# A change to a kernel

A Trainium2 kernel in raw Bass. Each change is traced through the code before it is run; then its result is given, and at the end why.

## The inputs

From the reference program:

~~~python
kernel_name = 'mk_prb_d1_jaxref_r4_5d60d1'
~~~

The reference program's inputs, by name, type and shape:

~~~text
L0_attn_x: float32 [2, 4096, 512]
L0_attn_W_to_kv: float32 [128, 512]
L0_attn_W_compress: float32 [64, 128]
L0_attn_ln_gamma: float32 [64]
L0_attn_ln_beta: float32 [64]
L0_attn_W_q_comp: float32 [64, 64]
L0_attn_W_kv_comp: float32 [128, 64]
L0_attn_W_comp2lat: float32 [128, 64]
L0_attn_W_out_res: float32 [512, 128]
L0_attn_b_out_res: float32 [512]
L0_ffn_router_w: float32 [16, 512]
L0_ffn_gate_w: float32 [16, 512, 256]
L0_ffn_up_w: float32 [16, 512, 256]
L0_ffn_down_w: float32 [16, 256, 512]
L0_ffn_shared_gate_w: float32 [512, 512]
L0_ffn_shared_up_w: float32 [512, 512]
L0_ffn_shared_down_w: float32 [512, 512]
~~~

## The kernel

This version passes the check below. Parts that the changes do not touch are left out, as marked.

~~~python
from contextlib import ExitStack
import math
import numpy as np
import concourse.bass as bass
from concourse import mybir
F32 = mybir.dt.float32
F32R = mybir.dt.float32r
BF16 = mybir.dt.bfloat16
I32 = mybir.dt.int32
ALU = mybir.AluOpType
ACT = mybir.ActivationFunctionType
AX = mybir.AxisListType
P = 128
B, T, D = 2, 4096, 512
# ... lines 15 to 20 stand in the diff
NG = N // GROUP
KD = D // P
FC = FS // P
RT = P
# ... lines 25 to 30 left out
QB = T // GROUP
# ... lines 32 to 34 left out
EH = EW // 2
CA = C + 1
def value(ap):
    return ap.bitcast(F32)
def parts(pe, dst, pairs, first=True, last=True):
    terms = [t for (sh, sl), (mh, ml) in pairs for t in ((sh, mh), (sh, ml), (sl, mh))]
    for i, (w, m) in enumerate(terms):
        mm = pe.matmul(dst, w, m, start=(first and i == 0), stop=(last and i == len(terms) - 1))
    return mm
def after(eng, sem, value):
    if isinstance(value, int) and value <= 0:
        return
# ... lines 47 to 53 stand in the diff
    v_d = nc.dram_tensor("v_scratch", (NG, P, GT * C), F32, kind="Internal").ap()
    base_d = nc.dram_tensor("base_scratch", (N, D), F32, kind="Internal").ap()
    ew_d = nc.dram_tensor("expert_parts", (E, P, 2, 2, EH), F32, kind="Internal").ap()
    xn_d = nc.dram_tensor("xn_scratch", (N, D), F32, kind="Internal").ap()
    list_d = nc.dram_tensor("token_list", (LIST, 2), I32, kind="Internal").ap()
    max_d = nc.dram_tensor("row_maxima", (NG * GT, P), F32, kind="Internal").ap()
    parts_d = nc.dram_tensor("expert_rows", (2 * N, D), F32, kind="Internal").ap()
    with ExitStack() as ctx:
        keep = lambda name, shape, dt: ctx.enter_context(nc.sbuf_tensor(name, shape, dt))
        ident = keep("ident", [P, P], F32)
        table = keep("table", [1, 2, NRT], I32)
        upto_tiles = keep("upto_tiles", [1, E], I32)
        ids_all = keep("ids_all", [P, NRT], I32)
        rows_all = keep("rows_all", [P, NRT], I32)
        w_tiles = keep("w_tiles", [P, NRT], F32)
        floor = nc.sbuf_base
        keep("shared_space", [P, 4 * 2 * EH + AHEAD * D], F32)
        def placed(name, shape, dt, words):
            return nc.alloc_sbuf_tensor_at(name, shape, dt, offset=floor + 4 * words)
        w = placed("w", [P, 2, 2, 2, EH], F32R, 0)
        rows = placed("rows", [P, AHEAD, D], F32, 8 * EH)
# ... lines 75 to 81 stand in the diff
        kh1 = keep("kh1", [P, N], F32R)
        vhl = keep("vhl", [P, NG, GT, 2 * C], F32R)
        mop = [keep(f"mo_{c}", [P, D], F32R) for c in "hl"]
        queries = [[keep(f"{name}_{i}", [P, GROUP], dt) for i in range(2)] for name, dt in (("qa", F32), ("qlm", F32R))]
        queries.insert(1, [keep(f"qh_{i}", [P, GROUP], F32R) for i in range(3)])
        masks = [keep(name, [P, P], BF16) for name in ("identb", "future")]
        base = [placed(f"base_{i}", [P, GT, D], F32, (4 * EH, 4 * EH + GT * D, 4 * EH + 2 * GT * D, 0)[i]) for i in range(4)]
        res = [keep(f"res_{i}", [P, D], F32) for i in range(2)]
        routed(nc, res, ew_d, xn_d, parts_d, ident, table, upto_tiles, ids_all, rows_all, w_tiles, q_d, k_d, v_d, max_d,
# ... lines 91 to 97 stand in the diff
    with ctx:
        sb = lambda name, shape, dt=F32: ctx.enter_context(nc.sbuf_tensor(name, shape, dt))
        ps = lambda name: ctx.enter_context(nc.psum_tensor(name, [P, 512], F32))
        sem = lambda name: ctx.enter_context(nc.semaphore(name))
        wgp, wup, wdp = [[sb(f"{w}_{c}", [P, KD, FS], F32R) for c in "hl"] for w in ("wg", "wu", "wd")]
# ... lines 103 to 109 stand in the diff
        upto = sb("upto", [P, E, E])
        powers = sb("powers", [P, 3, GT]); gap = [sb(f"gap_{i}", [P, GT]) for i in range(2)]; odds = sb("odds", [P, 2, GT])
        token = sb("token", [P, NG * GT, 2], I32)
        tok = [sb(f"tok_{i}", [P, GT, 2, 2], I32) for i in range(2)]
        ewp = [placed(f"ew_{c}", [P, EH], F32R, i * EH) for i, c in enumerate("hl")]
# ... lines 115 to 118 left out
        xT = [[placed(f"xT_0{c}", [P, KD, GROUP], F32R, 4 * EH + i * KD * GROUP) for i, c in enumerate("hl")],
              [sb(f"xT_1{c}", [P, KD, GROUP], F32R) for c in "hl"]]
        cs = [placed(f"cs_{i}", [P, 2, GROUP], F32, 8 * EH + 2 * i * GROUP) for i in range(2)]
        zeros = value(xT[1][1][:, :, :]).rearrange("p k t -> p (k t)")[:, 0:2 * LIST // P // 3]
        h = [sb(f"h_{c}", [P, FC, GROUP], F32R) for c in "hl"]
# ... lines 124 to 134 left out
        chs = sb("chs", [P, GROUP], F32R)
        t1, t2 = [placed(f"t{i + 1}", [P, GROUP], F32, 8 * EH + (4 + i) * GROUP) for i in range(2)]; chf = t1
        qks = [placed("qks_0", [P, GROUP], F32, 8 * EH - GROUP), sb("qks_1", [P, GROUP])]
# ... lines 138 to 141 left out
        half = sb("half", [P, 2, E]); spot = sb("spot", [P, 4, 2]); spoti = sb("spoti", [P, 2], I32)
        listed = xn4[:, 0, :].bitcast(I32).rearrange("p (c a b) -> p c a b", a=P, b=2); listf = xn4[:, 1, 0:2 * P].rearrange("p (c a) -> p c a", a=P)
        tile_p = sb("tile_p", [P, 2])
        tb = [ps("tb0"), ps("tb1")]
        lb, nb = ps("lb"), ps("nb")
# ... lines 147 to 151 left out
        mvc_done, rsc_done, cn_done = sem("mvc_done"), sem("rsc_done"), sem("cn_done")
        t_done, t_ev, l_done, mask_done = sem("t_done"), sem("t_ev"), sem("l_done"), sem("mask_done")
        lT_ev, lback_done, wqk_ev, ch_hi = sem("lT_ev"), sem("lback_done"), sem("wqk_ev"), sem("ch_hi")
        cT_done, ch_done, pos_done, pos_ev = sem("cT_done"), sem("ch_done"), sem("pos_done"), sem("pos_ev")
# ... lines 156 to 161 stand in the diff
        blank, gap_done, odds_chain, w_done = sem("blank"), sem("gap_done"), sem("odds_chain"), sem("w_done")
        sp_gate = sem("sp_gate")
        dve_gate, pe_gate, pool_gate = sem("dve_gate"), sem("pe_gate"), sem("pool_gate")
        st_xn, hi_done, split_done, ht_done, hh_done = sem("st_xn"), sem("hi_done"), sem("split_done"), sem("ht_done"), sem("hh_done")
        ew_in, ew_hi, ew_lo, ew_st = sem("ew_in"), sem("ew_hi"), sem("ew_lo"), sem("ew_st")
        te_done, weights_in = sem("te_done"), [sem(f"weights_in{i}") for i in range(3)]
        idx_done, listed_in, lf_done, li_done = sem("idx_done"), sem("listed_in"), sem("lf_done"), sem("li_done")
        cleared, t_hi, numbered = sem("cleared"), sem("t_hi"), sem("numbered")
# ... lines 170 to 176 stand in the diff
                 (upto[:, :, :], upto_in), (token[:, :, :], token_in)]
        CONSTS = 16 * len(loads)
        staged = (x4[1][:, :, :], xb4[1][:, :, :], xb4[0][:, :, :])
        x_g = x.rearrange("(g j p) d -> g p j d", j=GT, p=P)
# ... lines 181 to 202 left out
        def times(n, q):
            return 8 * (n - q)
        @block.sync
        def _(sp):
# ... lines 207 to 213 left out
            def load_cs(n, q):
                after(sp, qk_done, n - 1)
                hold(sp, sp_gate)
                sp.dma_start(cs[q][:, :, :], pick_g(rope_g, n)).then_inc(cs_in[q], 16)
            def first():
                load_x(0, 0)
                for dst, src in loads:
                    sp.dma_start(dst, src).then_inc(consts, 16)
                for i, (dst, src) in enumerate(zip(staged, (sh_gate, sh_up, sh_down))):
                    sp.dma_start(dst, src.rearrange("(k p) f -> p k f", p=P)).then_inc(weights_in[i], 16)
# ... lines 224 to 230 left out
            def load_ew(n, c):
# ... lines 232 to 234 left out
                for a, w in enumerate((gate_w, up_w)):
# ... lines 236 to 238 left out
            def store_ew(n, c):
                sp.wait_ge(ew_lo, 2 * n + c + 1)
                hold(sp, sp_gate)
                dst = ew_d[n] if isinstance(n, int) else ew_d[bass.ds(n, 1)].rearrange("o p a c f -> (o p) a c f")
                for a in range(2):
                    sp.dma_start(dst[:, a, c, :], value(ewp[a][:, :])).then_inc(ew_st, 16)
# ... lines 245 to 267 left out
                    hold(sp, sp_gate)
                    sp.dma_start(pick_g(base_g, s), xb4[1 - q][:, :, :]).then_inc(st_base[1 - q], 16)
            def store_qkv(n, q):
                sp.wait_ge(qk_done, n + 1)
# ... lines 272 to 284 stand in the diff
                sp.wait_ge(f_done, 4 * NG - 3)
                for a in range(2):
                    for c in range(2):
                        sp.dma_start(value(w[:, 1, a, c, :]), ew_d[0][:, a, c, :]).then_inc(w_in[0], 16)
            run(sp, first, step)
        @block.tensor
        def _(pe):
            def shared_gu(s, q, f):
# ... lines 293 to 302 left out
                for dst, w in ((g, wgp), (u, wup)):
                    mm = parts(pe, dst[:, :], [([a[:, k, f * P:(f + 1) * P] for a in w], [a[:, k, :] for a in xT[q]])
# ... lines 305 to 310 left out
                mm = parts(pe, gb[j][:, :], [([a[:, k, j * P:(j + 1) * P] for a in h], [a[:, k, :] for a in wdp])
                                             for k in range(*ks)], first=(ks[0] == 0), last=(ks[1] == FC))
                if ks[1] == FC:
                    mm.then_inc(d_done, 1)
# ... lines 315 to 322 stand in the diff
                    mm = pe.transpose(tb[1 - j % 2][:, k * P:(k + 1) * P], xn4[:, j, k * P:(k + 1) * P], ident[:, :])
                mm.then_inc(t_done, 1)
            def logits(n, q):
# ... lines 326 to 331 left out
            def logits_back(n):
                pe.wait_ge(lT_ev, n + 1)
                after(pe, qk_done, n)
                for j in range(GT):
                    mm = pe.transpose(nb[:, j * (C + E):(j + 1) * (C + E)], lT[:, j * P:(j + 1) * P], ident[0:C + E, 0:C + E])
                mm.then_inc(lback_done, 1)
            def turn_c(n):
                pe.wait_ge(cn_done, n + 1)
                hold(pe, pe_gate)
                for j in range(GT):
                    mm = pe.transpose(nb[:, j * P:(j + 1) * P], cn[:, j, :, :].rearrange("p a c -> p (a c)"), ident[:, :])
# ... lines 343 to 350 left out
                    mm = pe.matmul(lb[:, GT * E:(GT + 1) * E], ones[:, :], mask[:, i, :], start=(i == 0), stop=(i == GT - 1))
                mm.then_inc(pos_done, 1)
            def qkv(n):
# ... lines 354 to 363 stand in the diff
                    mm = pe.transpose(lb[0:1, c * HT:(c + 1) * HT], spot[0:HT, 0, c:c + 1], ident[0:HT, 0:HT])
                mm.then_inc(te_done, 1)
            def turn_numbers():
                pe.wait_ge(lf_done, 1)
                for c in range(2):
                    pe.transpose(nb[:, c * HT:(c + 1) * HT], listf[0:HT, c, :], ident[0:HT, 0:HT])
                    mm = pe.transpose(nb[:, NRT + c * HT:NRT + (c + 1) * HT], listed[0:HT, c, :, 1].bitcast(F32), ident[0:HT, 0:HT])
                mm.then_inc(li_done, 1)
            def first():
                pe.wait_ge(consts, CONSTS)
                for k in range(KD):
                    mm = pe.matmul(nb[:, k * C:(k + 1) * C], ht[:, k * P:(k + 1) * P], wcT[:, :], start=True, stop=True)
# ... lines 376 to 438 left out
        def _(act):
# ... lines 440 to 444 left out
            def hidden_high(s, f):
# ... lines 446 to 448 left out
                act.copy(h[0][:, f, :], ht[:, :]).then_inc(hh_done, 1)
            def expert_high(n, c):
                act.wait_ge(ew_in, 96 * n + 48 * c + 48)
                after(act, ew_st, 64 * n + 32 * c)
                act.copy(ewp[0][:, :], ew[:, :]).then_inc(ew_hi, 1)
# ... lines 454 to 456 left out
            def logits_out(n):
                act.wait_ge(l_done, n + 1)
                after(act, lback_done, n)
                act.copy(lT[:, :], lb[0:C + E, :]).then_inc(lT_ev, 1)
            def state_high(n):
                act.wait_ge(cT_done, n + 1)
                after(act, qkv_done, n)
                act.activation(chs[:, :], nb[:, :], ACT.Identity, scale=gam[:, 0:1], bias=bet[:, 0:1]).then_inc(ch_hi, 1)
            def weights_high():
# ... lines 466 to 471 stand in the diff
                         tb[1 - j % 2][:, :].rearrange("p (k t) -> p k t", k=KD)).then_inc(t_hi, 1)
            def first_step():
                weights_high()
                logits_out(0)
                expert_high(0, 0)
                silu(0, 0)
                hidden_high(0, 0)
                state_high(0)
# ... lines 480 to 485 stand in the diff
                silu(0, 2)
                hidden_high(0, 2)
                logits_out(1)
                expert_high(1, 0)
                silu(0, 3)
# ... lines 491 to 496 stand in the diff
                if known(n, 0):
                    return first_step()
                if known(n, 1):
# ... lines 500 to 511 left out
                    expert_high(n, 1)
                if s is not None:
                    silu(s, 3)
                if n is not None:
# ... lines 516 to 521 stand in the diff
            run(act, first, step)
        @block.vector
        def _(dve):
            LINKS = 17
            def linked(n, k):
                dve.wait_ge(chain, n * LINKS + k)
            def norm_sums(n, q):
                dve.wait_ge(x_in[q], times(n, q) + 16)
# ... lines 530 to 537 left out
            def norm(n, q):
# ... lines 539 to 541 left out
                for j in range(GT):
                    i = dve.tensor_scalar(xn4[:, j, :], x4[q][:, j, :], mvx[:, j, 0:1], rsx[:, j:j + 1],
                                          ALU.subtract, ALU.mult)
                i.then_inc(xn_done, 1)
            def compressed(n):
                dve.wait_ge(lback_done, n + 1)
                dve.tensor_copy(lc[:, :, :], nb[:, 0:GT * (C + E)].rearrange("p (j c) -> p j c", j=GT)).then_inc(chain, 1)
# ... lines 549 to 557 left out
            def choose(n):
# ... lines 559 to 561 left out
                for c in range(2):
# ... lines 563 to 568 left out
                    dve.tensor_tensor(pb[:, :, :], eq[:, :, :], rev, ALU.mult).then_inc(chain, 1)
# ... lines 570 to 574 left out
                    if c == 0:
                        dve.scalar_tensor_tensor(out=rest[:, :, :], in0=oh[:, 0, :, :], scalar=-BIG, in1=lg,
                                                 op0=ALU.mult, op1=ALU.add).then_inc(chain, 1)
                        linked(n, 8)
            def mask_and_gap(n, q):
# ... lines 580 to 582 left out
                dve.tensor_tensor(gap[q][:, :], top[:, 1, :], top[:, 0, :], ALU.subtract).then_inc(gap_done, 1)
            def normed(n):
                dve.wait_ge(rsc_done, n + 1)
                for j in range(GT):
                    i = dve.tensor_scalar(cn[:, j, :, :], lc[:, j, 0:C].unsqueeze(1).broadcast_to([P, 2, C]),
                                          mvc[:, j, 0:1], rsc[:, j:j + 1], ALU.subtract, ALU.mult)
                i.then_inc(cn_done, 1)
            def scaled(n):
                dve.wait_ge(ch_hi, n + 1)
                dve.tensor_scalar(chf[:, :], nb[:, :], gam[:, 0:1], bet[:, 0:1], ALU.mult, ALU.add).then_inc(chain, 1)
            def state_low(n):
                linked(n, 14)
                dve.tensor_tensor(chs[C:P, :], chf[C:P, :], value(chs[C:P, :]), ALU.subtract).then_inc(ch_done, 1)
            def slots(n, q):
# ... lines 597 to 601 left out
                for c in range(2):
                    i = dve.tensor_tensor(pk[:, c, :, :], oh[:, c, :, :], pb[:, :, :], ALU.mult)
# ... lines 604 to 609 left out
                after(dve, scattered[q], times(n, q) * 8)
                at = slice(n * GT, (n + 1) * GT) if isinstance(n, int) else bass.ds(n * GT, GT)
                dve.tensor_copy(tok[q][:, :, :, 0], token[:, at, :])
                dve.tensor_copy(slot[q][:, :, :], slotf[:, :, :]).then_inc(slot_done, 1)
            def roped(n, q):
# ... lines 615 to 622 stand in the diff
                dve.tensor_tensor(qks[q][:, :], t1[:, :], t2[:, :], ALU.add).then_inc(qk_done, 1)
            def hidden(s, f):
                t = 4 * s + f
                dve.wait_ge(sg_done, t + 1)
                after(dve, h_done, t)
                dve.tensor_tensor(ht[:, :], gb[2 * (f % 2) + 1][:, :], sg[f % 2][:, :], ALU.mult).then_inc(ht_done, 1)
            def hidden_low(s, f):
                dve.wait_ge(hh_done, 4 * s + f + 1)
                dve.tensor_tensor(h[1][:, f, :], ht[:, :], value(h[0][:, f, :]), ALU.subtract).then_inc(h_done, 1)
            def turned_low(n, q, j):
# ... lines 633 to 635 left out
                cols = slice(j * P, (j + 1) * P)
                dve.tensor_tensor(xT[q][1][:, :, cols], tb[1 - j % 2][:, :].rearrange("p (k t) -> p k t", k=KD),
                                  value(xT[q][0][:, :, cols]), ALU.subtract).then_inc(t_ev, 1)
            def expert_low(n, c):
                dve.wait_ge(ew_hi, 2 * n + c + 1)
                dve.tensor_tensor(ewp[1][:, :], ew[:, :], value(ewp[0][:, :]), ALU.subtract).then_inc(ew_lo, 1)
# ... lines 642 to 646 left out
            def first():
# ... lines 648 to 651 left out
                for i, number in enumerate((-0.5, -1.0, math.e)):
# ... lines 653 to 660 left out
                dve.wait_ge(wc_done, 1)
                dve.tensor_copy(wcr[:, :, 0:C], nb[:, 0:KD * C].rearrange("p (k c) -> p k c", k=KD)).then_inc(wc_ev, 1)
                dve.wait_ge(wc_ev, 1)
                dve.tensor_copy(wcrp[0][:, :, :], wcr[:, :, :]).then_inc(wc_ev, 1)
# ... lines 665 to 673 stand in the diff
                high, low = (wgp, wup, wdp)[i]
                dve.wait_ge(hi_done, i + 1)
                dve.tensor_tensor(low[:, :, :], staged[i], value(high[:, :, :]), ALU.subtract).then_inc(split_done, 1)
            links = [NG * LINKS]
# ... lines 678 to 681 left out
            def count_tiles():
                dve.wait_ge(xb_done, NG)
                dve.wait_ge(pos_ev, NG)
                link(dve.tensor_tensor(cnt[:, 0, :], carry[:, :], rt[:, GT, :], ALU.subtract))
# ... lines 686 to 691 left out
                link(dve.tensor_tensor(tri_b, upto[:, :, :], tiles_b(P, E), ALU.mult))
                link(dve.tensor_reduce(cnt[:, 3, :], tri_b, AX.X, ALU.add))
                link(dve.tensor_tensor(cnt[:, 4, :], cnt[:, 3, :], cnt[:, 2, :], ALU.subtract))
            def find_spots():
                wide = lambda ap: ap.unsqueeze(1).broadcast_to([P, 2, E])
                link(dve.tensor_tensor(half[:, :, :], tile_p[:, :].unsqueeze(2).broadcast_to([P, 2, E]), wide(cnt[:, 3, :]), ALU.is_ge))
                link(dve.tensor_reduce(spot[:, 0, :], half[:, :, :], AX.X, ALU.add))
                link(dve.tensor_tensor(half[:, :, :], half[:, :, :], wide(cnt[:, 2, :]), ALU.mult))
                link(dve.tensor_reduce(spot[:, 1, :], half[:, :, :], AX.X, ALU.add))
                link(dve.tensor_tensor(spot[:, 2, :], tile_p[:, :], spot[:, 1, :], ALU.subtract))
                link(dve.scalar_tensor_tensor(out=spot[:, 3, :], in0=spot[:, 0, :], scalar=float(REGION // RT),
                                              in1=spot[:, 2, :], op0=ALU.mult, op1=ALU.add))
# ... lines 704 to 714 left out
            def numbers_of_tiles():
                dve.wait_ge(li_done, 1)
                link(dve.tensor_copy(ids_all[:, :], nb[:, 0:NRT]))
                dve.tensor_scalar(rows_all[:, :], ids_all[:, :], N - 1, None, ALU.bitwise_and).then_inc(numbered, 1)
                link(dve.tensor_copy(w_tiles[:, :], nb[:, NRT:2 * NRT]))
            def first_step():
# ... lines 721 to 731 left out
                state_low(0)
                expert_low(0, 0)
                norm(1, 1)
                hidden(0, 1)
                hidden_low(0, 1)
                roped(0, 0)
                expert_low(0, 1)
                for j in range(GT):
                    turned_low(1, 1, j)
                    if j == 1:
                        slots(0, 0)
            def second_step():
                hidden(0, 2)
                hidden_low(0, 2)
# ... lines 746 to 755 left out
                state_low(1)
                expert_low(1, 1)
                for j in range(GT):
                    added(0, 0, j)
                    if j == 0:
                        roped(1, 1)
                    turned_low(2, 0, j)
                    if j == 1:
                        slots(1, 1)
            def step(s, n, q):
                if known(n, 0):
                    return first_step()
                if known(n, 1):
                    return second_step()
# ... lines 770 to 808 left out
                if n is not None:
                    roped(n, q)
                for j in range(GT):
                    if more:
                        turned_low(n + 1, 1 - q, j)
                    if s is not None:
                        added(s, 1 - q, j)
                    if j == 1 and n is not None:
                        slots(n, q)
            run(dve, first, step)
        @block.gpsimd
        def _(pool):
            def root(n, per, mv, rs, waited, done):
                pool.wait_ge(waited, n + 1)
# ... lines 823 to 826 left out
            def biased(s, n, q):
# ... lines 828 to 832 left out
                after(pool, st_base[q], times(n, q))
# ... lines 834 to 837 left out
            def weighted(n, q):
                first_w, second_w = (tok[q][:, :, c, 1].bitcast(F32) for c in range(2))
                pool.wait_ge(gap_done, n + 1)
                after(pool, scattered[q], times(n, q) * 8)
# ... lines 842 to 849 left out
                pool.tensor_tensor(second_w, odds[:, 0, :], first_w, ALU.mult).then_inc(w_done, 1)
# ... lines 851 to 853 left out
            def step(s, n, q):
# ... lines 855 to 867 left out
                for j in range(GT):
                    for c in range(2):
                        pool.indirect_dma_start(list_d[:, :], bass.IndirectOffsetOnAxis(ap=slot[q][:, j, c:c + 1], axis=0),
# ... lines 871 to 876 left out
            for c in range(2):
                pool.indirect_dma_start(listed[0:HT, c, :, :].rearrange("p a b -> p (a b)"), None, list_d.rearrange("(r c) o -> r (c o)", c=P),
                                        bass.IndirectOffsetOnAxis(ap=spoti[0:HT, c:c + 1], axis=0)).then_inc(listed_in, 16)
            pool.wait_ge(listed_in, 32)
            pool.wait_ge(qk_done, NG)
            pool.wait_ge(numbered, 1)
            for t in range(AHEAD):
                pool.indirect_dma_start(rows[:, t, :], None, xn_d[:, :],
                                        bass.IndirectOffsetOnAxis(ap=rows_all[:, t:t + 1], axis=0)).then_inc(rows_in[t], 16)
ORDER = [b * QB + m for b in range(B) for i in range(QB // 2) for m in (QB - 1 - i, i)]
# ... lines 887 to 892 left out
def routed(nc, res, ew_d, xn_d, parts_d, ident, table, upto_tiles, ids_all, rows_all, w_tiles, q_d, k_d, v_d, max_d,
           khl, kh1, vhl, mop, queries, masks, w_kv, w_c2l, w_outT, tri_in, w_vT, gamma, beta, fold_in,
           w, rows, rows_in, w_in, stored, st_base, base_d, base, base_in):
    with ExitStack() as ctx:
        sb = lambda name, shape, dt=F32: ctx.enter_context(nc.sbuf_tensor(name, shape, dt))
        ps = lambda name: ctx.enter_context(nc.psum_tensor(name, [P, 512], F32))
        sem = lambda name: ctx.enter_context(nc.semaphore(name))
        pair = lambda name: [sem(name + "0"), sem(name + "1")]
        FK = FE // P
        rT = [[sb(f"rT_{i}{c}", [P, KD, RT], F32R) for c in "hl"] for i in range(2)]
        hT = [[sb(f"hT_{i}{c}", [P, FK, RT], F32R) for c in "hl"] for i in range(2)]
# ... lines 904 to 913 left out
        tb, gu, mb = [[ps(f"e{n}{i}") for i in range(2)] for n in ("tb", "gu", "mb")]
# ... lines 915 to 947 left out
        def _(sp):
            def load(e, q, at):
                if at is not None:
                    done = sp.value_load(upto_tiles[0:1, at], min_val=1, max_val=NRT + 1)
# ... lines 952 to 954 left out
                for a in range(2):
                    for c in range(2):
                        sp.dma_start(value(w[:, 1 - q, a, c, :]), src[:, a, c, :]).then_inc(w_in[q], 16)
# ... lines 958 to 976 left out
        def _(pe):
# ... lines 978 to 988 left out
            def turn(t):
                for k in range(KD):
                    mm = pe.transpose(tb[t % 2][:, k * P:(k + 1) * P], rows[:, t % AHEAD, k * P:(k + 1) * P], ident[:, :])
# ... lines 992 to 1018 left out
            def max_scores(g, t):
# ... lines 1020 to 1023 left out
                key = n // QB * T + c * GROUP
# ... lines 1025 to 1080 left out
        def _(act):
            def turned(t):
                act.wait_ge(t_done, t + 1)
                after(act, gu_done, t - 1)
                act.copy(rT[t % 2][0][:, :, :], tb[t % 2][:, :].rearrange("p (k t) -> p k t", k=KD)).then_inc(t_hi, 1)
# ... lines 1086 to 1089 left out
            def hidden_turned(t):
                act.wait_ge(hb_done, t + 1)
                after(act, d_done, t - 1)
                act.copy(hT[t % 2][0][:, :, :], hb[:, 0:FE].rearrange("p (k t) -> p k t", k=FK)).then_inc(hT_hi, 1)
# ... lines 1094 to 1097 left out
            def load_block(n):
                q, at = n % 2, slice(n * GROUP, (n + 1) * GROUP)
# ... lines 1100 to 1102 left out
                for half in (slice(0, C), slice(C, P)):
                    act.dma_start(ka[q][half, :], k_d[:, at]).then_inc(qkv_in[q], 16)
                    act.dma_start(qa[q][half, :], q_d[:, at]).then_inc(qkv_in[q], 16)
                act.dma_start(va[q][:, :, :].rearrange("p j c -> p (j c)"), v_d[n]).then_inc(qkv_in[q], 16)
            def split_high(n, which):
                q, at = n % 2, slice(n * GROUP, (n + 1) * GROUP)
# ... lines 1109 to 1112 left out
                dst, src = ((khl[:, at], ka[q][:, :]), (qh[n % 3][:, :], qa[q][:, :]), (kh1[0:C, at], ka[q][0:C, :]),
                            (vhl[:, n, :, 0:C], va[q][:, :, :]))[which]
                act.copy(dst, src).then_inc(highs, 1)
            def load_folds():
                act.wait_ge(highs, 4 * NG)
                act.wait_ge(k_low, NG)
                for dst, src in ((wz, w_kv), (wo, w_outT), (wc[:, :], w_c2l), (wv[:, :], w_vT), (gam[:, :], gamma),
                                 (bet[:, :], beta), (fold[:, 0, :], fold_in)):
                    act.dma_start(dst, src).then_inc(const_in, 16)
            def folded(step):
                act.wait_ge(mo_done, step + 1)
                if step == 0:
                    act.copy(mo, mb[1][0:C, :]).then_inc(mo_ev, 1)
                elif step == 1:
                    act.copy(fold2[:, :], mb[1][0:C, 0:P]).then_inc(mo_ev, 1)
                else:
                    act.copy(mo2, mb[1][:, :])
                    act.copy(mop[0][:, :], mb[1][:, :]).then_inc(mo_ev, 1)
            def load_queries(k):
                at = slice(ORDER[k] * GROUP, (ORDER[k] + 1) * GROUP)
                for half in (slice(0, C), slice(C, P)):
                    act.dma_start(qa[k][half, :], q_d[:, at]).then_inc(q_in, 16)
                act.dma_start(value(qlm[k][C:C + 1, :]), max_d.rearrange("(g j) p -> g (j p)", j=GT)[ORDER[k]:ORDER[k] + 1, :]
# ... lines 1136 to 1139 left out
            for t in range(TILES):
# ... lines 1141 to 1165 left out
                if t == LAST_SLOT + 2:
                    act.wait_ge(lowt_done, 1)
                    act.copy(turned_max[:, :], mb[0][0:NG * GT, 0:P]).then_inc(lowt_ev, 1)
                    act.wait_ge(lowt_ev, 1)
                    act.dma_start(max_d[:, :], value(turned_max[:, :])).then_inc(max_st, 16)
            act.wait_ge(q_in, 96)
            act.wait_ge(m_done, FIRST_MAX[NG])
            for k in range(2):
                act.copy(qh[k][:, :], qa[k][:, :]).then_inc(q_split, 1)
            downed(TILES - 1)
        @block.vector
        def _(dve):
            def turned(t):
                dve.wait_ge(t_hi, t + 1)
                dve.tensor_tensor(rT[t % 2][1][:, :, :], tb[t % 2][:, :].rearrange("p (k t) -> p k t", k=KD),
                                  value(rT[t % 2][0][:, :, :]), ALU.subtract).then_inc(t_lo, 1)
            def hidden(t):
                dve.wait_ge(sg_done, t + 1)
                after(dve, hb_done, t - 1)
                dve.tensor_tensor(h[t % 2][:, :], gu[t % 2][:, FE:2 * FE], sg[t % 2][:, :], ALU.mult).then_inc(h_done, 1)
            def hidden_turned(t):
                dve.wait_ge(hT_hi, t + 1)
                dve.tensor_tensor(hT[t % 2][1][:, :, :], hb[:, 0:FE].rearrange("p (k t) -> p k t", k=FK),
                                  value(hT[t % 2][0][:, :, :]), ALU.subtract).then_inc(hT_lo, 1)
            def split_low(n, which):
                q, at = n % 2, slice(n * GROUP, (n + 1) * GROUP)
                if which == 0:
                    dve.wait_ge(highs, 4 * n + 1)
                    dve.tensor_tensor(khl[C:P, at], ka[q][C:P, :], value(khl[C:P, at]), ALU.subtract).then_inc(k_low, 1)
                if which == 3:
                    dve.wait_ge(highs, 4 * n + 4)
                    dve.tensor_tensor(vhl[:, n, :, C:2 * C], va[q][:, :, :], value(vhl[:, n, :, 0:C]),
                                      ALU.subtract).then_inc(v_low, 1)
# ... lines 1199 to 1208 left out
            def fold_inputs():
                dve.wait_ge(const_in, CONSTS)
                dve.tensor_tensor(wz, wz, wo, ALU.add).then_inc(sum_w, 1)
                dve.tensor_scalar(fold[:, 0, :], fold[:, 0, :], gam[:, 0:1], None, ALU.mult).then_inc(fold_ev, 1)
# ... lines 1213 to 1216 left out
            def folded_low():
                dve.wait_ge(mo_ev, 3)
                dve.tensor_tensor(mop[1][:, :], mo2, value(mop[0][:, :]), ALU.subtract).then_inc(mo_ev, 1)
            for q in range(2):
                i = dve.memset(value(qlm[q][C:P, :]), 0.0)
# ... lines 1222 to 1246 left out
            for k in range(2):
                dve.wait_ge(q_split, k + 1)
                dve.tensor_tensor(qlm[k][0:C, :], qa[k][0:C, :], value(qh[k][0:C, :]), ALU.subtract)
        @block.gpsimd
        def _(pool):
            def gather(t):
                after(pool, t_done, t - AHEAD + 1)
                pool.indirect_dma_start(rows[:, t % AHEAD, :], None, xn_d[:, :],
                                        bass.IndirectOffsetOnAxis(ap=rows_all[:, t:t + 1], axis=0)).then_inc(rows_in[t % AHEAD], 16)
            def scatter(t):
                pool.wait_ge(d_ev, t + 2)
                pool.indirect_dma_start(parts_d[:, :], bass.IndirectOffsetOnAxis(ap=ids_all[:, t:t + 1], axis=0),
                                        res[t % 2][:, :], None, bounds_check=2 * N - 1, oob_is_err=False
                                        ).then_inc(stored[t % 2], 16)
            for t in range(TILES):
# ... lines 1262 to 1266 left out
                at = slice(n * GROUP, (n + 1) * GROUP)
                if n < NG and part == 0:
                    pool.memset(value(kh1[C:P, at]), 0.0).then_inc(blank, 1)
                if n < NG and part == 4:
                    pool.wait_ge(blank, 2 * n + 1)
                    pool.memset(value(kh1[C:C + 1, at]), 1.0).then_inc(blank, 1)
            scatter(TILES - 1)
            pool.wait_ge(blank, 2 * NG)
def attend(nc, q_d, max_d, base_d, parts_d, out, ident, khl, kh1, vhl, mop, queries, masks, stored, base, base_in, placed):
    with ExitStack() as ctx:
        sb = lambda name, shape, dt=F32: ctx.enter_context(nc.sbuf_tensor(name, shape, dt))
        ps = lambda name, banks=1: ctx.enter_context(nc.psum_tensor(name, [P, 512 * banks], F32))
        sem = lambda name: ctx.enter_context(nc.semaphore(name))
        NE, NP, NQ, NB = 2, 4, 3, 4
# ... lines 1281 to 1287 left out
        prp = [[placed(f"pr_{i}{c}", [P, 2 * GROUP], F32R, 4 * EH - (4 - 2 * i - a) * 2 * GROUP) for a, c in enumerate("hl")]
               for i in range(2)]
        prp += [[sb(f"pr_{i}{c}", [P, 2 * GROUP], F32R) for c in "hl"] for i in range(2, NP)]
        oT = [[placed(f"oT_{i}{c}", [P, GROUP], F32R, 8 * EH + (2 * i + a) * GROUP) for a, c in enumerate("hl")] for i in range(2)]
# ... lines 1292 to 1305 left out
        def spread(n, lo, hi):
# ... lines 1307 to 1309 left out
            at = lambda rows, late: [(lo + (hi - lo) * (i + late) / len(rows), row) for i, row in enumerate(rows)]
            return at(wide, 0.0) + at(narrow, 0.5) if wide else at(narrow, 0.5)
# ... lines 1312 to 1314 left out
        rank = {n: k for k, n in enumerate(ORDER)}
        group_steps = [[i for i, row in enumerate(steps) if row[0] == n] for n in ORDER]
# ... lines 1317 to 1326 left out
        def span(i):
            n, kb, count = steps[i]
            off = max(0, kb - GT * (n % QB)) * P
            return slice(off, GROUP * count)
        block = ctx.enter_context(nc.Block())
        @block.sync
        def _(sp):
            def load_queries(k):
                q, at = k % NQ, slice(ORDER[k] * GROUP, (ORDER[k] + 1) * GROUP)
# ... lines 1336 to 1339 left out
                for half in (slice(0, C), slice(C, P)):
                    sp.dma_start(qa[q][half, :], q_d[:, at]).then_inc(q_in[q], 16)
                sp.dma_start(value(qlm[q][C:C + 1, :]), rows_of_max[ORDER[k]:ORDER[k] + 1, :]).then_inc(q_in[q], 16)
# ... lines 1343 to 1363 left out
        def _(pe):
            def scores(i):
# ... lines 1366 to 1370 left out
                at, to, own = n // QB * T + kb * P, span(i).start, kb - GT * (n % QB)
                for c in range(count):
                    dst, key = sc[i % 2][:, c * GROUP + to:(c + 1) * GROUP], slice(at + c * P, at + (c + 1) * P)
                    pe.matmul(dst, khl[:, key], qh[k % NQ][:, to:GROUP], start=True, stop=False)
                    mm = pe.matmul(dst, kh1[:, key], qlm[k % NQ][:, to:GROUP], start=False, stop=own < 0)
# ... lines 1376 to 1378 left out
            def outputs(i):
# ... lines 1380 to 1386 left out
                for c in range(count):
                    b, at = n // QB * QB + (kb + c) // GT, slice(c * GROUP + to, (c + 1) * GROUP)
                    for a in range(2):
                        mm = pe.matmul(ob[k % 2][:, to:GROUP], vhl[:, b, (kb + c) % GT, :], prp[i % NP][a][:, at],
# ... lines 1391 to 1412 left out
        def _(act):
            def queries_high(k):
# ... lines 1415 to 1418 left out
                act.copy(qh[q][:, :], qa[q][:, :]).then_inc(q_high, 1)
            def exps(i):
# ... lines 1421 to 1423 left out
                for dst in (ex[i % NE], prp[i % NP][0]):
                    e = act.activation(dst[:, span(i)], sc[i % 2][:, span(i)], ACT.Exp, scale=SCALE)
                e.then_inc(e_done, 1)
            def output_high(k):
                act.wait_ge(pv_done, final[k] + 1)
                after(act, p_done, GT * (k - 1))
                act.copy(oT[k % 2][0][:, :], ob[k % 2][:, :]).then_inc(o_hi, 1)
# ... lines 1431 to 1438 left out
        def _(dve):
            def queries_low(k):
                q = k % NQ
                dve.wait_ge(q_high, k - 1)
                dve.tensor_tensor(qlm[q][0:C, :], qa[q][0:C, :], value(qh[q][0:C, :]), ALU.subtract).then_inc(q_low, 1)
            def make_low(i):
                dve.wait_ge(e_done, i + 1)
                after(dve, pv_done, i - NP + 1)
                dve.tensor_tensor(prp[i % NP][1][:, span(i)], ex[i % NE][:, span(i)], value(prp[i % NP][0][:, span(i)]),
                                  ALU.subtract).then_inc(low_done, 1)
            def output_low(k):
                dve.wait_ge(o_hi, k + 1)
                dve.tensor_tensor(oT[k % 2][1][:, :], ob[k % 2][:, :], value(oT[k % 2][0][:, :]), ALU.subtract).then_inc(o_ev, 1)
            def combine(k, j):
# ... lines 1453 to 1459 left out
                dve.scalar_tensor_tensor(out=row, in0=pj[j % 2][:, :], scalar=lr[k % 2][:, 2 * j:2 * j + 1], in1=row,
                                         op0=ALU.mult, op1=ALU.add).then_inc(p_ev, 1)
            dve.tensor_copy(last[:, :], ident[:, C - 1:C + 1]).then_inc(ready, 1)
            dve.memset(value(qlm[2][C:P, :]), 0.0).then_inc(blank, 1)
# ... lines 1464 to 1487 left out
                add_rows(k, 1)
def rope_tables():
    f = np.float32
# ... lines 1491 to 1499 stand in the diff
    f = np.float32
    i = np.arange(P)
    tri = np.stack([(i[:, None] < i[None, :]).astype(f), np.where(i[None, :] > i[:, None], f(NEG), f(0)).astype(f)])
    rev = np.tile((E - np.arange(E)).astype(f), (P, GT, 1))
    start = np.tile((np.arange(E) * REGION).astype(f), (P, 1, 1))
    upto = (np.arange(E)[None, :] <= np.arange(E)[:, None]).astype(f)
    upto = np.tile(upto, (P, 1, 1))
    token = np.arange(2 * N, dtype=np.int32).reshape(2, NG * GT, P).transpose(2, 1, 0)
    tile_p = (np.arange(P)[:, None] + np.array([0, NRT // 2])[None, :]).astype(f)
    fold = np.eye(C, dtype=f)
    fold[C - 1, :] = -1
    fold[:, C - 1] = 0
    return np.eye(P, dtype=f), tri, np.concatenate([rev, start], axis=1), upto, token, tile_p, fold
def kernel(**inputs):
    import concourse.bacc as bacc
    from concourse.bass_utils import run_bass_kernel_spmd
# ... lines 1516 to 1527 stand in the diff
        "sh_down": a["L0_ffn_shared_down_w"], "rope": rope_tables(), "ident_in": ident, "tri_in": tri,
        "route_in": route, "upto_in": upto, "token_in": token, "tile_p_in": tile_p,
        "fold_in": fold,
    }
    arrays = {name: np.ascontiguousarray(v) for name, v in arrays.items()}
# ... lines 1533 to 1535 left out
    out = nc.dram_tensor("out", (B, T, D), F32, kind="ExternalOutput").ap()
    build(nc, **args, out=out)
    r = run_bass_kernel_spmd(nc, [arrays], core_ids=[0])
    return r.results[0]["out"]
~~~

## The check

Each version is built for the chip and then run in the instruction-level simulator with its race detector on. The run must end, and the outputs must be finite and agree with the reference within bounds. A version can fail by a data race, a semaphore race, a deadlock, NaN or inf, wrong values, a read of memory that it has not written, or a refusal by the build. The simulator fills memory that was never written with NaN and refuses most reads of bytes that still belong to an earlier tile. The race detector takes semaphore waits and drains, with what follows from them, as order. Queue order serves between TensorE's matmuls and transposes, except in the row-tile case below; on another engine it does not order a compute instruction's write after an earlier compute instruction's read, whatever the distance. It also counts as data races, when nothing orders them, two engines on one PSUM bank and 32-partition quadrant, reads included; two matmuls from different row tiles of one tiling mode into one bank and quadrant; and two Pool instructions in which different Q7 cores both read or both write the same 16 partitions, the cores being counted from each operand's start partition. A wait on an engine's compute instruction covers its earlier compute instructions. Most reads of SBUF or PSUM bytes last written under another tensor's name are refused, padding included.

## Change 1, to the kernel above

~~~diff
--- before.py
+++ after.py
@@ -15,6 +15,7 @@
 N = B * T
 E, FE, FS = 16, 256, 512
 C = 64
+R = C // 2
 LAT = 128
 GT = 4
 GROUP = GT * P
@@ -47,7 +48,7 @@
     eng.wait_ge(sem, value)
 def hold(eng, gate):
     eng.sem_inc(gate, 1)
-def build(nc, x, w_kv, w_compT, gamma, beta, w_qk, w_qk_swap, w_vT, w_c2l, w_outT, b_out, routerT,
+def build(nc, x, w_kv, w_compT, gamma, beta, w_qk, w_vT, w_c2l, w_outT, b_out, routerT,
           gate_w, up_w, down_w, sh_gate, sh_up, sh_down, rope, ident_in, tri_in, route_in, upto_in, token_in, tile_p_in, fold_in, out):
     q_d = nc.dram_tensor("q_scratch", (C, N), F32, kind="Internal").ap()
     k_d = nc.dram_tensor("k_scratch", (C, N), F32, kind="Internal").ap()
@@ -75,7 +76,7 @@
         sems = lambda name, count: [ctx.enter_context(nc.semaphore(f"{name}{i}")) for i in range(count)]
         rows_in, base_in = sems("rows_in", AHEAD), sems("base_in", 4)
         w_in, st_base, stored = sems("w_in", 2), sems("st_base", 2), sems("rstored", 2)
-        prepare(nc, x, w_kv, w_compT, gamma, beta, w_qk, w_qk_swap, w_vT, b_out, routerT, sh_gate, sh_up,
+        prepare(nc, x, w_kv, w_compT, gamma, beta, w_qk, w_vT, b_out, routerT, sh_gate, sh_up,
                 sh_down, rope, ident_in, tri_in, route_in, upto_in, token_in, tile_p_in, q_d, k_d, v_d, base_d, xn_d, list_d,
                 ident, table, upto_tiles, ids_all, rows_all, w_tiles, ew_d, gate_w, up_w, down_w, w, rows, rows_in, w_in, st_base, placed)
         khl = keep("khl", [P, N], F32R)
@@ -91,7 +92,7 @@
                khl, kh1, vhl, mop, queries, masks, w_kv, w_c2l, w_outT, tri_in, w_vT, gamma, beta, fold_in,
                w, rows, rows_in, w_in, stored, st_base, base_d, base, base_in)
         attend(nc, q_d, max_d, base_d, parts_d, out, ident, khl, kh1, vhl, mop, queries, masks, stored, base, base_in, placed)
-def prepare(nc, x, w_kv, w_compT, gamma, beta, w_qk, w_qk_swap, w_vT, b_out, routerT, sh_gate, sh_up,
+def prepare(nc, x, w_kv, w_compT, gamma, beta, w_qk, w_vT, b_out, routerT, sh_gate, sh_up,
             sh_down, rope, ident_in, tri_in, route_in, upto_in, token_in, tile_p_in, q_d, k_d, v_d, base_d, xn_d, list_d,
             ident, table, upto_tiles, ids_all, rows_all, w_tiles, ew_d, gate_w, up_w, down_w, w, rows, rows_in, w_in, st_base, placed):
     ctx = ExitStack()
@@ -103,7 +104,7 @@
         wcr = sb("wcr", [P, KD, C + E])
         wcrp = [sb(f"wcr_{c}", [P, KD, C + E], F32R) for c in "hl"]
         wcT = sb("wcT", [P, C])
-        wqk = sb("wqk", [P, 2, 2 * C]); wqkp = [sb(f"wqk_{c}", [P, 2, 2 * C], F32R) for c in "hl"]
+        wqk = sb("wqk", [P, 2 * C]); wqkp = [sb(f"wqk_{c}", [P, 2 * C], F32R) for c in "hl"]
         gam = sb("gam", [P, 1]); bet = sb("bet", [P, 1]); bias = sb("bias", [P, D])
         tri = sb("tri", [P, 2, P]); before = sb("before", [P, P], BF16); ones = sb("ones", [P, P], BF16)
         rt = sb("rt", [P, 5, E])
@@ -156,6 +157,7 @@
         qkv_done, qk_done, v_done, slot_done = sem("qkv_done"), sem("qk_done"), sem("v_done"), sem("slot_done")
         f_done, sg_done, h_done = sem("f_done"), sem("sg_done"), sem("h_done")
         d_done, d_ev = sem("d_done"), sem("d_ev")
+        swap_done, straight = sem("swap_done"), sem("straight")
         scattered = [sem("scattered0"), sem("scattered1")]
         st_qkv = [sem("st_qkv0"), sem("st_qkv1")]
         rope_done, cs_in, x_chain = sem("rope_done"), [sem("cs_in0"), sem("cs_in1")], sem("x_chain")
@@ -170,7 +172,7 @@
         loads = [(ident[:, :], ident_in), (ht[:, :], w_kv), (wcT[:, :], w_compT),
                  (wcr[:, :, C:C + E], routerT.rearrange("(k p) e -> p k e", p=P)),
                  (tri[:, :, :], tri_in.rearrange("a p c -> p a c")), (rt[:, :, :], route_in),
-                 *((wqk[h:h + C, i, :], w) for h in (0, C) for i, w in enumerate((w_qk, w_qk_swap))),
+                 *((wqk[h:h + C, :], w_qk) for h in (0, C)),
                  *((gam[h:h + C, :], gamma) for h in (0, C)), *((bet[h:h + C, :], beta) for h in (0, C)),
                  (bias[:, :], b_out.partition_broadcast(P)),
                  (tile_p[:, :], tile_p_in),
@@ -272,13 +274,15 @@
                 sp.wait_ge(v_done, n + 1)
                 hold(sp, sp_gate)
                 cols = slice(n * GROUP, (n + 1) * GROUP) if isinstance(n, int) else bass.ds(n * GROUP, GROUP)
-                sp.dma_start(q_d[:, cols], qks[q][0:C, :]).then_inc(st_qkv[q], 16)
-                sp.dma_start(k_d[:, cols], qks[q][C:2 * C, :]).then_inc(st_qkv[q], 16)
+                for half in range(2):
+                    rows_d, at = slice(half * R, half * R + R), 2 * half * R
+                    sp.dma_start(q_d[rows_d, cols], qks[q][at:at + R, :]).then_inc(st_qkv[q], 16)
+                    sp.dma_start(k_d[rows_d, cols], qks[q][at + R:at + 2 * R, :]).then_inc(st_qkv[q], 16)
                 vdst = v_d[n] if isinstance(n, int) else v_d[bass.ds(n, 1)].rearrange("o p c -> (o p) c")
                 sp.dma_start(vdst, vs[q][:, :, :].rearrange("p j c -> p (j c)")).then_inc(st_qkv[q], 16)
             def first_expert():
                 for q in range(2):
-                    sp.wait_ge(st_qkv[q], 48 * NG // 2)
+                    sp.wait_ge(st_qkv[q], 80 * NG // 2)
                 sp.wait_ge(st_xn, 16 * NG)
                 sp.wait_ge(ew_lo, 2 * NG)
                 sp.wait_ge(ew_st, 64 * NG)
@@ -315,8 +319,6 @@
             def turn(n, j):
                 if j == 0:
                     pe.wait_ge(xn_done, n + 1)
-                if j == 1:
-                    after(pe, rope_done, n)
                 if j > 1:
                     pe.wait_ge(t_ev, 4 * n + j - 1)
                 for k in range(KD):
@@ -354,10 +356,8 @@
                 pe.wait_ge(ch_done, n + 1)
                 if known(n, 0):
                     pe.wait_ge(wqk_ev, 2)
-                for i, dst in enumerate((nb, tb[0])):
-                    pe.matmul(dst[:, :], wqkp[0][:, i, :], chs[:, :], start=True, stop=False)
-                    mm = pe.matmul(dst[:, :], wqkp[1][:, i, :], chs[:, :], start=False, stop=True)
-                mm.then_inc(qkv_done, 1)
+                pe.matmul(nb[:, :], wqkp[0][:, :], chs[:, :], start=True, stop=False)
+                pe.matmul(nb[:, :], wqkp[1][:, :], chs[:, :], start=False, stop=True).then_inc(qkv_done, 1)
             def turn_tiles():
                 pe.wait_ge(idx_done, 1)
                 for c in range(2):
@@ -466,6 +466,11 @@
                 for i, ((dst, _), src) in enumerate(zip((wgp, wup, wdp), staged)):
                     act.wait_ge(weights_in[i], 16)
                     act.copy(dst[:, :, :], src).then_inc(hi_done, 1)
+            def swapped(n):
+                act.wait_ge(straight, n + 1)
+                after(act, qk_done, n)
+                act.copy(t2[0:C, :], nb[C:P, :])
+                act.copy(t2[C:P, :], nb[0:C, :]).then_inc(swap_done, 1)
             def turned(n, q, j):
                 act.wait_ge(t_done, 4 * n + j + 1)
                 act.copy(xT[q][0][:, :, j * P:(j + 1) * P],
@@ -480,6 +485,7 @@
                 silu(0, 1)
                 hidden_high(0, 1)
                 expert_high(0, 1)
+                swapped(0)
                 for j in range(GT):
                     turned(1, 1, j)
             def second_step():
@@ -491,6 +497,7 @@
                 hidden_high(0, 3)
                 state_high(1)
                 expert_high(1, 1)
+                swapped(1)
                 for j in range(GT):
                     turned(2, 0, j)
             def step(s, n, q):
@@ -516,6 +523,8 @@
                     state_high(n)
                 if s is not None:
                     hidden_high(s, 3)
+                if n is not None:
+                    swapped(n)
                 if n is not None and not known(n, NG - 1):
                     for j in range(GT):
                         turned(n + 1, 1 - q, j)
@@ -614,11 +623,13 @@
             def roped(n, q):
                 dve.wait_ge(qkv_done, n + 1)
                 dve.wait_ge(cs_in[q], times(n, q) + 16)
-                dve.tensor_tensor(t1[:, :], nb[:, :], cs[q][:, 0, :], ALU.mult)
-                dve.tensor_tensor(t2[:, :], tb[0][:, :], cs[q][:, 1, :], ALU.mult).then_inc(rope_done, 1)
-                after(dve, st_qkv[q], times(n, q) * 3)
+                dve.tensor_tensor(t1[:, :], nb[:, :], cs[q][:, 0, :], ALU.mult).then_inc(straight, 1)
+                after(dve, st_qkv[q], times(n, q) * 5)
                 dve.wait_ge(cn_done, n + 1)
                 dve.tensor_copy(vs[q][:, :, 0:C - 1], cn[:, :, 0, 0:C - 1]).then_inc(v_done, 1)
+            def roped_swapped(n, q):
+                dve.wait_ge(swap_done, n + 1)
+                dve.tensor_tensor(t2[:, :], t2[:, :], cs[q][:, 1, :], ALU.mult).then_inc(rope_done, 1)
                 dve.wait_ge(rope_done, n + 1)
                 dve.tensor_tensor(qks[q][:, :], t1[:, :], t2[:, :], ALU.add).then_inc(qk_done, 1)
             def hidden(s, f):
@@ -665,9 +676,9 @@
                 dve.wait_ge(wc_ev, 2)
                 dve.tensor_tensor(wcrp[1][:, :, :], wcr[:, :, :], value(wcrp[0][:, :, :]), ALU.subtract).then_inc(wc_ev, 1)
                 dve.wait_ge(wc_ev, 3)
-                dve.tensor_copy(wqkp[0][:, :, :], wqk[:, :, :]).then_inc(wqk_ev, 1)
+                dve.tensor_copy(wqkp[0][:, :], wqk[:, :]).then_inc(wqk_ev, 1)
                 dve.wait_ge(wqk_ev, 1)
-                dve.tensor_tensor(wqkp[1][:, :, :], wqk[:, :, :], value(wqkp[0][:, :, :]), ALU.subtract).then_inc(wqk_ev, 1)
+                dve.tensor_tensor(wqkp[1][:, :], wqk[:, :], value(wqkp[0][:, :]), ALU.subtract).then_inc(wqk_ev, 1)
                 for j in range(GT):
                     turned_low(0, 0, j)
             def weights_low(i):
@@ -736,6 +747,7 @@
                 hidden_low(0, 1)
                 roped(0, 0)
                 expert_low(0, 1)
+                roped_swapped(0, 0)
                 for j in range(GT):
                     turned_low(1, 1, j)
                     if j == 1:
@@ -760,6 +772,8 @@
                     if j == 0:
                         roped(1, 1)
                     turned_low(2, 0, j)
+                    if j == 0:
+                        roped_swapped(1, 1)
                     if j == 1:
                         slots(1, 1)
             def step(s, n, q):
@@ -813,6 +827,8 @@
                         turned_low(n + 1, 1 - q, j)
                     if s is not None:
                         added(s, 1 - q, j)
+                    if j == 0 and n is not None:
+                        roped_swapped(n, q)
                     if j == 1 and n is not None:
                         slots(n, q)
             run(dve, first, step)
@@ -1491,9 +1507,8 @@
     inv = f(1.0) / np.power(f(10000.0), np.arange(0, C, 2, dtype=f) / f(C)).astype(f)
     angle = np.arange(T, dtype=f)[:, None] * inv[None, :]
     cos, sin = np.cos(angle).astype(f), np.sin(angle).astype(f)
-    cos = np.concatenate([cos, cos], axis=1).T
-    sin = np.concatenate([-sin, sin], axis=1).T
-    one = np.stack([np.concatenate([cos, cos]), np.concatenate([sin, sin])], axis=1)
+    cos, sin = cos.T, sin.T
+    one = np.stack([np.concatenate([cos] * 4), np.concatenate([-sin, -sin, sin, sin])], axis=1)
     seq = one.reshape(2 * C, 2, QB, GROUP).transpose(2, 0, 1, 3)
     return np.ascontiguousarray(np.concatenate([seq] * B))
 def shape_tables():
@@ -1516,12 +1531,11 @@
     a = {name: np.asarray(v) for name, v in inputs.items()}
     wq, wkv = a["L0_attn_W_q_comp"], a["L0_attn_W_kv_comp"]
     wqT, wkT, wvT = wq.T, wkv[:C].T, wkv[C:].T
-    swap = lambda w: np.concatenate([w[:, C // 2:], w[:, :C // 2]], axis=1)
     ident, tri, route, upto, token, tile_p, fold = shape_tables()
     arrays = {
         "x": a["L0_attn_x"].reshape(N, D), "w_kv": a["L0_attn_W_to_kv"], "w_compT": a["L0_attn_W_compress"].T,
         "gamma": a["L0_attn_ln_gamma"][:, None], "beta": a["L0_attn_ln_beta"][:, None],
-        "w_qk": np.concatenate([wqT, wkT], axis=1), "w_qk_swap": np.concatenate([swap(wqT), swap(wkT)], axis=1),
+        "w_qk": np.concatenate([wqT[:, :R], wkT[:, :R], wqT[:, R:], wkT[:, R:]], axis=1),
         "w_vT": wvT, "w_c2l": a["L0_attn_W_comp2lat"], "w_outT": a["L0_attn_W_out_res"].T, "b_out": a["L0_attn_b_out_res"],
         "routerT": a["L0_ffn_router_w"].T, "gate_w": a["L0_ffn_gate_w"], "up_w": a["L0_ffn_up_w"],
         "down_w": a["L0_ffn_down_w"], "sh_gate": a["L0_ffn_shared_gate_w"], "sh_up": a["L0_ffn_shared_up_w"],
~~~

### Trace

1. The hunks, in order.
- `R = C // 2` = 32 is added.
- `build` and `prepare` lose the `w_qk_swap` parameter.
- `wqk` and `wqkp` shrink from [P, 2, 128] to [P, 128].
- Semaphores `swap_done` and `straight` are new.
- `loads` brings two `wqk` halves where it brought four pieces.
- `store_qkv` issues four q/k DMAs and one v DMA on `st_qkv[q]`; `first_expert` waits for 80 * NG // 2.
- PE `turn` loses its `rope_done` wait at j == 1.
- PE `qkv` writes bank `nb` only, no longer `tb[0]`.
- ACT gains `swapped(n)`: `nb` into `t2`, halves exchanged, called in all step forms.
- DVE `roped` is split into `roped` and `roped_swapped`.
- The weight split becomes 2-D.
- `rope_tables` and the host `w_qk` take a new row order.

2. Row order. Host `w_qk` has columns q[0:32], k[0:32], q[32:64], k[32:64], 128 in all. `wqk[h:h + C, :]` is filled at 0 and 64, so all 128 partitions are written before `consts` reaches `CONSTS`, which is computed from `len(loads)`. The matmul gives `nb` rows 0-31 q low, 32-63 k low, 64-95 q high, 96-127 k high. `swapped` puts rows 64-127 into `t2[0:64]` and rows 0-63 into `t2[64:128]`, so q low meets q high and k low meets k high. The old form was low*cos - high*sin and high*cos + low*sin. The new table is cos four times and `[-sin, -sin, sin, sin]` of 32 rows each: rows 0-63 take -sin, rows 64-127 take +sin. The signs match. The stack is [128, 2, T], which `reshape(2 * C, 2, QB, GROUP)` accepts.

3. Stores. half = 0: `rows_d` 0:32, `at` 0, q from `qks[0:32]`, k from 32:64. half = 1: `rows_d` 32:64, `at` 64, q from 64:96, k from 96:128. `q_d` and `k_d` regain their old row order, all 64 rows written.

4. Counts on `st_qkv[q]`. Each group adds 5 * 16 = 80. `times(n, q)` is 8 * (n - q): for n = 2, q = 0 it is 16, times 5 gives 80, one earlier group. n = 3, q = 1 also gives 80. n = 15, q = 1 gives 560, seven groups. NG = 8192 / 512 = 16, and the final wait is 640 = 8 * 80. The waits ask for every increment issued so far on that semaphore, so a later DMA cannot stand in for an earlier one. The `qks[q]` write in `roped_swapped` comes after the same DVE wait in `roped`, so it is covered too.

5. Operands of the new ACT copies. ScalarE may read fp32 PSUM and write SBUF. Each copy spans 64 partitions starting at 0 or 64 and taken from dim 0. Is a different start partition for input and output allowed? The Trainium skill, on SBUF, requires dim 0 to step one row for each operand, and gives each operand its own start address; both copies meet that. The DVE multiply has inputs `t2` and `cs`, both starting at partition 0, and is element-by-element in place.

6. Does ACT meet DVE on bank `nb`? DVE's `t1` multiply reads `nb` and increments `straight`; `swapped` waits for `straight >= n + 1`. Between that and `roped_swapped`, DVE runs `vs` (SBUF), then `expert_low` (SBUF) in the first step, or `turned_low`/`added`, which read a `tb` bank or a down-projection bank. None reads `nb`. The PE's next `nb` write is `logits_back(n + 1)`, after `qk_done >= n + 1`. That increment is on the add, which follows DVE's wait for `swap_done >= n + 1`. The second copy carries the increment, and the check's rule makes it cover the first. At the end, `turn_numbers` waits for `lf_done`, a point in the tail long after the last `swap_done` wait if DVE makes it; that line is left out. The printed listing gathers sit behind `count_tiles`, whose DVE instructions follow every `roped_swapped`, so the ordering stands through `spoti` and `listed_in`.

7. `t2` and `t1`. ACT's write of `t2` for n = 1 needs the add of n = 0 finished: `after(act, qk_done, n)` asks for 1. For n = 0 there is no earlier user of `t2` in the printed lines. DVE's in-place multiply waits for `swap_done`, so ACT's writes are visible. The add waits for `rope_done >= n + 1`, incremented by the multiply, later in the queue than the `t1` multiply, so both inputs have completed. `chf` is `t1`: `scaled(n + 1)` overwrites it after `ch_hi`, which follows `cT_done`, hence PE `turn_c(n + 1)`, after `logits_back(n + 1)` with its `qk_done` wait. The reads by the add are finished. `rows` overlays `t2` at the end, and Pool waits for `qk_done >= NG` before gathering.

8. `cs[q]` is now read later. `load_cs(n)` waits for `qk_done >= n - 1`; for n = 2 that is 1, the add of group 0, after its `cs` reads. Closed.

9. The removed wait. `turn(n, 1)` writes `tb[1 - 1]` = `tb[0]`. `qkv` no longer touches `tb[0]`, so its last readers are ACT `turned(n - 1, ., 3)` and DVE `turned_low(n - 1, ., 3)`. Is anything left to order them? `turn(n, 0)` waits for `xn_done >= n + 1`, incremented by DVE `norm(n)`. For n = 1, `norm(1, 1)` is in `first_step`, after the `turned_low(0, 0, j)` loop of `first`. For n = 2, `turned_low(1, 1, 3)` ends `first_step`, and the norm of group 2 belongs to the following step by the same pattern (those lines are left out, but `norm` for group n + 1 must precede `turned_low(n + 1)`, and `tb[1]` at j == 0 depends on the same order). The wait covers DVE's reads, and `turned_low` follows ACT's copy through `t_hi`. For j = 3, `t_ev >= 4n + 2` covers j = 1's read of `tb[0]`.

10. Did the removed wait serve another buffer? It let PE know DVE had reached `roped(n - 1)`. Later PE writes of `nb` have `qk_done`. The waits of `logits` and `shared_gu` are left out; the printed `h_done`, `ch_done` and `lT_ev` paths do not use `rope_done`. No printed access loses its order.

11. Deadlock, first step. ACT: ..., `expert_high(0, 1)`, `swapped(0)`, `turned(1, 1, j)`. DVE: `roped(0, 0)`, `expert_low(0, 1)`, `roped_swapped(0, 0)`, `turned_low(1, 1, j)`. `expert_low(0, 1)` needs `ew_hi` = 2, issued before `swapped`. `straight` = 1 comes from `roped`. No cycle.
Second step. ACT: `expert_high(1, 1)`, `swapped(1)`, `turned(2, 0, j)`. DVE: `added(0, 0, 0)`, `roped(1, 1)`, `turned_low(2, 0, 0)`, `roped_swapped(1, 1)`. `turned_low(2, 0, 0)` needs ACT's `turned`, behind `swapped(1)`, whose `straight` is already given. `added` needs PE work fed by `hidden_high(0, 3)`, earlier on ACT. PE `turn(2, 2)` needs `t_ev` = 9, given by `turned_low(2, 0, 0)`.
General step: `roped(n, q)` precedes the loop and ACT's `swapped(n)` precedes `turned`. In the last group, n = 15, there is no `turned_low`, but `roped_swapped` still runs at j = 0. With n None neither side calls its half.

12. `qkv` and the weight split. Start and stop on `nb` form one group of two matmuls, [128,128] by [128,512], one bank. `wqkp` high is written before low reads it (`wqk_ev` 1), and PE waits for `wqk_ev` 2. `store_qkv` waits for `qk_done` and `v_done`, both still incremented once per group. Two semaphores are added and SBUF shrinks by 3 * 512 bytes per partition.

13. Weighing. No fault follows from the printed lines. The riskiest new access is ACT's read of `nb` with the cross-partition write to `t2`; it is closed by `act.wait_ge(straight, n + 1)`, `after(act, qk_done, n)` and DVE's `swap_done` wait ahead of the increment of `qk_done`. Next is the dropped `rope_done` wait, closed by `pe.wait_ge(xn_done, n + 1)`. The remaining risk is in left-out lines that might have leaned on `rope_done` or the old 48 count. The forecast is a pass.

Verdict before the run: it passes the check (chance of passing: 90 in 100).

### Result

The version passed the check. It also gave the right result on a Trainium2 chip.

## Why change 1 passed

A near version failed with a data race:

~~~text
PsumBankConflict: PSUM bank conflict (core 0): Activation READ(nb) and the earlier DVE READ(nb) both use PSUM bank 3, partitions 64-95, and nothing orders them: the earlier instruction is DVE instruction #80 and engine Activation is only synchronized with DVE instructions through #78.
Prior Instruction I-2925 : DVE TensorTensor wait:S[cs_in0]>=16 out=[dt.float32@t1_61_set:[[512, 128], [1, 512]]] in=[dt.float32@nb_set:[[512, 128], [1, 512]], dt.float32@cs_0_58_set:[[1024, 128], [1, 512]]] op=AluOpType.mult 
Current Instruction I-2388 : ACT TensorCopy wait:S[qkv_done]>=1 out=[dt.float32@t2_62_set:[[512, 64], [1, 512]]] in=[dt.float32@nb_set+32768:[[512, 64], [1, 512]]] 
~~~

From that version to this one (the hunks that bear on the fault; 3 others are left out):

~~~diff
--- before.py
+++ after.py
@@ -158,5 +158,5 @@
         f_done, sg_done, h_done = sem("f_done"), sem("sg_done"), sem("h_done")
         d_done, d_ev = sem("d_done"), sem("d_ev")
-        swap_done = sem("swap_done")
+        swap_done, straight = sem("swap_done"), sem("straight")
         scattered = [sem("scattered0"), sem("scattered1")]
         st_qkv = [sem("st_qkv0"), sem("st_qkv1")]
@@ -468,5 +468,5 @@
                     act.copy(dst[:, :, :], src).then_inc(hi_done, 1)
             def swapped(n):
-                act.wait_ge(qkv_done, n + 1)
+                act.wait_ge(straight, n + 1)
                 after(act, qk_done, n)
                 act.copy(t2[0:C, :], nb[C:P, :])
@@ -624,10 +624,11 @@
                 dve.wait_ge(qkv_done, n + 1)
                 dve.wait_ge(cs_in[q], times(n, q) + 16)
-                dve.tensor_tensor(t1[:, :], nb[:, :], cs[q][:, 0, :], ALU.mult)
-                dve.wait_ge(swap_done, n + 1)
-                dve.tensor_tensor(t2[:, :], t2[:, :], cs[q][:, 1, :], ALU.mult).then_inc(rope_done, 1)
+                dve.tensor_tensor(t1[:, :], nb[:, :], cs[q][:, 0, :], ALU.mult).then_inc(straight, 1)
                 after(dve, st_qkv[q], times(n, q) * 5)
                 dve.wait_ge(cn_done, n + 1)
                 dve.tensor_copy(vs[q][:, :, 0:C - 1], cn[:, :, 0, 0:C - 1]).then_inc(v_done, 1)
+            def roped_swapped(n, q):
+                dve.wait_ge(swap_done, n + 1)
+                dve.tensor_tensor(t2[:, :], t2[:, :], cs[q][:, 1, :], ALU.mult).then_inc(rope_done, 1)
                 dve.wait_ge(rope_done, n + 1)
                 dve.tensor_tensor(qks[q][:, :], t1[:, :], t2[:, :], ALU.add).then_inc(qk_done, 1)
~~~

The change makes ACT a second reader of the q/k product in PSUM tensor `nb`. In `swapped`, it copies `nb[C:P, :]` and `nb[0:C, :]` into `t2`, while DVE multiplies all of `nb` into `t1`. Both follow the same matmuls, so waiting for those alone leaves the two reads side by side.

`act.wait_ge(straight, n + 1)` keeps this right: `straight` is incremented by the `t1` multiply itself, so ACT starts only once that read is complete.

The near version had `act.wait_ge(qkv_done, n + 1)` there. Its message names this pair: I-2388, an ACT copy from `nb_set+32768` (partition 64) waiting `qkv_done>=1`, and I-2925, the DVE multiply of `nb` into `t1`, DVE #80, when ACT was synchronized only through #78.

The deciding rule is in the check and the PSUM skill page: two engines on one bank and quadrant conflict, reads included. The page measures wrong read data and status 1004 on trn2; the near version was not run on a chip.

On the other side, DVE waits for `swap_done` before the add that increments `qk_done`, and `logits_back` waits for `qk_done` before PE rewrites `nb`. Moving `roped_swapped` later lets DVE do other work during the copies.

The trace in hindsight. Step 6 decided it: it asked whether ACT meets DVE on `nb` and closed that with `straight`, the same line whose absence the near version's message shows. The counts recompute: 80 per group on `st_qkv`, 560 for n = 15, 640 at the end, `t_ev` 9 for `turn(2, 2)`, and 1536 bytes saved.

Step 9 inferred the place of `norm` for group 2 from left-out lines. Steps 6 and 10 also leaned on left-out lines: the body of `added`, the tail before `lf_done`, and the waits of `logits` and `shared_gu`. The pass settles those doubts for the simulator's run, including the dropped `rope_done` wait. The chip run gave the right result as well.

To carry over. When a change gives a second engine a read of a PSUM bank and 32-partition quadrant that another engine also reads after the same matmul, check that one reader is ordered after the other's read, for example by a wait on a semaphore incremented by that read or by a later compute instruction of its engine, and not only after the matmul.
